# A change to a kernel

A Trainium2 kernel in raw Bass. Each change is traced through the code before it is run; then its result is given, and at the end why.

## The inputs

From the reference program:

~~~python
kernel_name = 'mk_flamingo_gated_d1_seqx_r8_6bb5d5'
~~~

The reference program's inputs, by name, type and shape:

~~~text
x: float32 [64, 128, 128]
ctx_1024: float32 [64, 77, 128]
mask_1x1xSxS2_ik0: int32 [1, 1, 128, 77]
g_xattn: float32 [1]
g_ffn: float32 [1]
L0_xattn_Wq: float32 [8, 8]
L0_xattn_Wk: float32 [8, 8]
L0_xattn_Wv: float32 [8, 8]
L0_xattn_Wo: float32 [128, 128]
L0_xattn_bo: float32 [128]
L0_ffn_shared_w1: float32 [256, 128]
L0_ffn_shared_w2: float32 [128, 256]
L0_ffn_expert_w1: float32 [8, 256, 128]
L0_ffn_expert_w2: float32 [8, 128, 256]
L0_ffn_router_w: float32 [8, 128]
L0_ffn_ln_gamma: float32 [128]
L0_ffn_ln_beta: float32 [128]
~~~

## The kernel

This version passes the check below. Parts that the changes do not touch are left out, as marked.

~~~python
import numpy as np
import concourse.bass as bass
from concourse import mybir
from contextlib import ExitStack
FP32 = mybir.dt.float32
BF16 = mybir.dt.bfloat16
I32 = mybir.dt.int32
FP32R = mybir.dt.float32r
ALU = mybir.AluOpType
ACT = mybir.ActivationFunctionType
AX = mybir.AxisListType
P = 128
B, SQ, D = 64, 128, 128
SK = 77
H = 16
HD = D // H
GH = 4
G = H // GH
GR = P // G
GK = GH * SK
SP = SK + 1
CH = 3
CR = GH * SP // CH
PIECES = 6
QB = 4
NQ = B // QB
XC = 8
QUANT = 14
E, F = 8, 256
FB = F // P
NE = E + 1
EPS = 1e-5
TOKENS = B * SQ
REGION = TOKENS + P
ROW = D + 4
NT = -(-(TOKENS // P + E - 1) // 12) * 12
LG = 384
RK = LG + 4 * 8
TOT = RK + 4 * 8
PARTS = 3
MR = P - SK
PAYS = 4
SLOTS = 6
NG = NT // 2 // SLOTS
MASKED = -1e20
BANK = 512
def ge(eng, sem, value):
    if not isinstance(value, int) or value > 0:
        eng.wait_ge(sem, value)
def build(nc, A):
    ctx = ExitStack()
    with ctx:
        def sb(name, shape, dt=FP32):
            return ctx.enter_context(nc.sbuf_tensor(name, shape, dt))
        def sem(name):
            return ctx.enter_context(nc.semaphore(name))
        PS = ctx.enter_context(nc.psum_tensor("PS", [P, 8, BANK], FP32))
        X = sb("X", [P, B, ROW])
        ctxq = sb("ctxq", [CR, 2, QB, CH, D])
        own = sb("own", [CR, CH, GR])
        ident = sb("ident", [P, P])
        identb = sb("identb", [P, P], BF16)
        ones = sb("ones", [P, P])
# ... lines 64 to 79 left out
        MT = sb("MT", [P, P])
        WVO = sb("WVO", [P, D])
# ... lines 82 to 86 left out
        gamma = sb("gamma", [P, 1])
        beta = sb("beta", [P, 1])
        w1n = sb("w1n", [P, NE, FB, D])
        w2n = sb("w2n", [P, NE, F])
        wabs = sb("wabs", [P, NE, FB])
        half = sb("half", [P, NE, FB])
        nhalf = sb("nhalf", [P, NE, FB])
        wabs2 = sb("wabs2", [P, NE])
        half2 = sb("half2", [P, NE])
        nhalf2 = sb("nhalf2", [P, NE])
        rw = sb("rw", [E, D])
        carrier = sb("carrier", [P, 1])
        RWT = sb("RWT", [P, E])
        st = sb("st", [P, B, 6])
        mv = sb("mv", [P, B, 2])
        ve = sb("ve", [P, B])
        sd = sb("sd", [P, B])
        rstd = sb("rstd", [P, B])
        nmr = sb("nmr", [P, B])
        xn = sb("xn", [P, QB, D])
        hx = sb("hx", [P, QB, D])
        bo_part = sb("bo_part", [P, 3, D], BF16)
        bo_rest = sb("bo_rest", [P, D])
        bo3 = sb("bo3", [P, D], BF16)
        xT = sb("xT", [P, 2, QB * P])
# ... lines 112 to 114 left out
        kbd = sb("kbd", [P, 2, QB, GH, SP])
        vm = sb("vm", [CR, 2, CH, G, GR])
        nm = sb("nm", [P, 2, H])
        nm_rest = sb("nm_rest", [P, H])
        nm3 = sb("nm3", [P, PARTS * H], BF16)
        shared = sb("shared", [P, 2 * G * CH * P])
        PT = shared[0:CR, :].rearrange("p (s g c) -> p s g c", s=2, g=G)
        rinv = sb("rinv", [P, P])
        oT = sb("oT", [P, P])
        lg = sb("lg", [P, B, E])
        lmax = sb("lmax", [P, B])
        eq = sb("eq", [P, QB, E])
        rank = sb("rank", [P, E])
# ... lines 128 to 131 left out
        topp = sb("topp", [P, B])
        hq = sb("hq", [P, BANK])
        veq = sb("veq", [P, QB])
        invq = sb("invq", [P, QB])
# ... lines 136 to 186 left out
        kp_psum, kp_copied, kbd_ready = sem("kp_psum"), sem("kp_copied"), sem("kbd_ready")
        maskpad_ready = sem("maskpad_ready")
        maskT_psum, maskT_copied = sem("maskT_psum"), sem("maskT_copied")
        scores_ready, max_ready = sem("scores_ready"), sem("max_ready")
        split_step, nm_split = sem("split_step"), sem("nm_split")
        nmT_psum, moving_ready = sem("nmT_psum"), sem("moving_ready")
        shifted, exp_done = sem("shifted"), sem("exp_done")
        pv_done, o_ready, proj_done, x1_done = sem("pv_done"), sem("o_ready"), sem("proj_done"), sem("x1_done")
        x1_stats, rinv_done = sem("x1_stats"), sem("rinv_done")
        h_ready, hT_psum, hT_copied, logits_done = sem("h_ready"), sem("hT_psum"), sem("hT_copied"), sem("logits_done")
        aggregated, logits_kept = sem("aggregated"), sem("logits_kept")
        root_step = sem("root_step")
        eq_ready, ranks_psum, pos_ready, tables_ready = (sem(x) for x in ("eq_ready", "ranks_psum", "pos_ready", "tables_ready"))
        rw_psum, rw_copied = sem("rw_psum"), sem("rw_copied")
        thresholds_ready, w2_scaled = sem("thresholds_ready"), sem("w2_scaled")
        sorted_out = [sem(f"sorted_out{k}") for k in range(PAYS)]
        pads_out, carried = sem("pads_out"), sem("carried")
        tile_in = [sem(f"tile_in{k}") for k in range(SLOTS)]
        xh_ready, tileT_psum, tileT_copied, h_part, split_done = (sem(x) for x in ("xh_ready", "tileT_psum", "tileT_copied", "h_part", "split_done"))
        zs_psum, zr_psum, silu_done, y_psum, y_sum, res_ready = (sem(x) for x in ("zs_psum", "zr_psum", "silu_done", "y_psum", "y_sum", "res_ready"))
        out_done = [sem(f"out_done{k}") for k in range(SLOTS)]
        block = ctx.enter_context(nc.Block())
        N_W = 8
        FIRST = B // XC
        @block.sync
        def _(sp):
            def load_x(c):
                n = B // XC
                sp.dma_start(X[:, c * n:(c + 1) * n, 0:D],
                             A["x"][c * n:(c + 1) * n].rearrange("b q d -> q b d")).then_inc(x_in[c], 16)
            def load_ctx(q, s):
                ge(sp, vm_ready, QB * (q - 1))
                for i in range(GH):
                    row, end = i * SP, i * SP + SK
                    while row < end:
                        c = row // CR
                        stop = min(end, (c + 1) * CR)
                        k = row - i * SP
                        sp.dma_start(ctxq[row - c * CR:stop - c * CR, s, :, c, :],
                                     A["ctx"][bass.ds(q * QB, QB), k:k + stop - row].rearrange("b k d -> k b d")).then_inc(ctx_in[s], 16)
                        row = stop
            def load_ctxp(q):
                ge(sp, ctxT_psum, q)
                sp.dma_start(ctxp[:], A["ctx"][q * QB:(q + 1) * QB].rearrange("b k d -> k b d")).then_inc(ctxp_in, 16)
# ... lines 231 to 257 left out
            def group(g, first=False):
                for k in range(SLOTS):
                    if not first:
                        sp.wait_ge(out_done[k], 32 * g)
                    for a in range(2):
                        row = sp.value_load(tile_row[0:1, bass.ds((g * SLOTS + k) * 2 + a, 1)], min_val=0, max_val=E * REGION)
                        sp.dma_start(tin[:, k, a, :], A["rows"][bass.ds(row, P), :]).then_inc(tile_in[k], 16)
            group(0, True)
            with sp.Fori(0, NG - 1) as gi:
                group(gi + 1)
# ... lines 268 to 270 left out
        def _(pool):
            n = [0]
            def step(ins):
                n[0] += 1
                ins.then_inc(pool_c, 1)
                pool.wait_ge(pool_c, n[0])
            def band(t, pattern, base_lo, base_hi, cm):
                step(nc.gpsimd.affine_select(out=t, in_=t, compare_op=ALU.is_ge, fill=0.0, base=base_lo,
                                             pattern=pattern, channel_multiplier=cm))
                step(nc.gpsimd.affine_select(out=t, in_=t, compare_op=ALU.is_ge, fill=0.0, base=base_hi,
                                             pattern=[[-s, c] for s, c in pattern], channel_multiplier=-cm))
            step(nc.gpsimd.memset(ident[:], 0.0))
            step(nc.gpsimd.affine_select(out=ident[:], in_=ident[:], compare_op=ALU.not_equal, fill=1.0,
                                         base=0, pattern=[[-1, P]], channel_multiplier=1))
            step(nc.gpsimd.memset(headsel[:], 1.0))
            band(headsel[:], [[-HD, H], [0, HD]], 0, HD - 1, 1)
            step(nc.gpsimd.memset(onesb[:], 1.0))
            step(nc.gpsimd.tensor_copy(identb[:], ident[:]))
            step(nc.gpsimd.memset(maskpad[:], 0.0))
            pool.sem_inc(masks_early, 1)
            step(nc.gpsimd.memset(ctxq[:], 0.0))
            pool.sem_inc(ctx_zeroed, 1)
            step(nc.gpsimd.memset(kbd[:], 0.0))
            step(nc.gpsimd.tensor_tensor(rowsel[:], headsel[:, 0:GH, 0], headsel[:, GH:2 * GH, 0], ALU.add))
            for g in (2, 3):
                step(nc.gpsimd.tensor_tensor(rowsel[:], rowsel[:], headsel[:, g * GH:(g + 1) * GH, 0], ALU.add))
            step(nc.gpsimd.memset(vm[:], 0.0))
            step(nc.gpsimd.memset(own[:], 1.0))
            for c in range(CH):
                band(own[:, c], [[-SP, GH], [0, HD]], CR * c, SK - 1 - CR * c, 1)
            for t, value in ((mhalf, -0.5), (threehalf, 1.5), (minus, -1.0), (var_scale, 1.0 + EPS), (var_add, EPS * EPS), (zeroq, 0.0)):
                step(nc.gpsimd.memset(t[:], value))
            def expand_keys(b):
                q, j = b // QB, b % QB
                pool.wait_ge(kp_copied, q + 1)
                ge(pool, shifted, 2 * (b - 2 * QB) + 2)
                nc.gpsimd.tensor_tensor(kbd[:, q % 2, j, :, 0:SK], kp[:, j].unsqueeze(1).broadcast_to([P, GH, SK]),
                                        rowsel[:].unsqueeze(2).broadcast_to([P, GH, SK]), ALU.mult).then_inc(kbd_ready, 1)
# ... lines 309 to 332 left out
            def two_heads(t, chunk, group_):
                return bass.AP(t.tensor, t.offset, [list(t.ap[0]), [chunk + HD, CH], [group_, G], [1, 2 * HD]])
            def make_vm(b):
                q, j = b // QB, b % QB
                if j == 0:
                    pool.wait_ge(ctx_in[q % 2], 16 * PIECES * (q // 2 + 1))
                ge(pool, pv_done, b - 1)
                nc.gpsimd.tensor_tensor(two_heads(vm[:, b % 2], P, GR), two_heads(ctxq[:, q % 2, j], D, GR),
                                        two_heads(own[:], GR, 0), ALU.mult).then_inc(vm_ready, 1)
            def split_max(b):
                pool.wait_ge(max_ready, 2 * b + 2)
                ge(pool, nmT_psum, b)
                nc.gpsimd.tensor_copy(nm3[:, 0:H], nm[:, b % 2]).then_inc(split_step, 1)
                pool.wait_ge(split_step, 3 * b + 1)
                nc.gpsimd.tensor_tensor(nm_rest[:], nm[:, b % 2], nm3[:, 0:H], ALU.subtract).then_inc(split_step, 1)
                pool.wait_ge(split_step, 3 * b + 2)
                nc.gpsimd.tensor_copy(nm3[:, H:2 * H], nm_rest[:]).then_inc(split_step, 1)
                pool.wait_ge(split_step, 3 * b + 3)
                nc.gpsimd.tensor_tensor(nm3[:, 2 * H:3 * H], nm_rest[:], nm3[:, H:2 * H], ALU.subtract).then_inc(nm_split, 1)
# ... lines 352 to 364 left out
            def row_of(idx):
                return bass.IndirectOffsetOnAxis(ap=idx.bitcast(mybir.dt.uint32), axis=0)
            def store_rows(b):
                pool.wait_ge(pos_ready, b // QB + 1)
                nc.gpsimd.indirect_dma_start(out=A["rows"][:, :], out_offset=row_of(pos_i[:, b:b + 1]),
                                             in_=X[:, b, :], in_offset=None).then_inc(sorted_out[b % PAYS], 16)
            for b in range(B + 3):
                q, j = b // QB, b % QB
                if j == 0 and q >= 2:
                    root(q - 2, 1)
                if 1 <= b < B + 1:
                    make_vm(b - 1)
                if b >= 1 and b + QB - 1 < B:
                    expand_keys(b + QB - 1)
                if j == 3 and q >= 1:
                    root(q - 1, 0)
                if q >= 4:
# ... lines 382 to 390 left out
            def carry(n):
                pool.wait_ge(carried, n + 1)
                nc.gpsimd.tensor_tensor(carrier[:], rank[:, 0:1], rank[:, 0:1], ALU.add).then_inc(carried, 1)
            nc.gpsimd.memset(carrier[:], 0.0).then_inc(carried, 1)
            def group(g):
                for k in range(SLOTS):
                    pool.wait_ge(res_ready, g * SLOTS + k + 1)
                    carry(g * SLOTS + k)
                    for a in range(2):
                        nc.gpsimd.indirect_dma_start(out=A["out"].rearrange("b q d -> (b q) d"),
                                                     out_offset=row_of(tin[:, k, a, ROW - 1:ROW]),
                                                     in_=res[:, k, a, :], in_offset=None,
                                                     bounds_check=TOKENS - 1, oob_is_err=False).then_inc(out_done[k], 16)
# ... lines 404 to 406 left out
        def _(dve):
            n = [0]
            def step(ins, signal=None):
                if signal is not None:
                    ins.then_inc(signal, 1)
                    dve.wait_ge(signal, 1)
                    return
                n[0] += 1
                ins.then_inc(dve_c, 1)
                dve.wait_ge(dve_c, n[0])
            def gather_stats(lo, hi):
                for b in range(lo, hi):
                    if b % (B // XC) == 0:
                        dve.wait_ge(x_in[b // (B // XC)], 16)
                    ins = nc.vector.bn_stats(st[:, b, :], X[:, b, 0:D])
                step(ins)
                for b in range(lo, hi):
                    ins = nc.vector.bn_aggr(mv[:, b, :], st[:, b, :])
                step(ins)
            def add_eps(of, nth):
                nc.vector.tensor_scalar(ve[:, of], mv[:, of, 1], EPS, None, ALU.add).then_inc(var_ready, 1)
                dve.wait_ge(var_ready, nth)
            def scales(of, nth):
                dve.wait_ge(sd_ready, nth)
                step(nc.vector.reciprocal(rstd[:, of], sd[:, of]))
                step(nc.vector.tensor_tensor(sd[:, of], rstd[:, of], rstd[:, of], ALU.mult))
                step(nc.vector.tensor_tensor(sd[:, of], sd[:, of], ve[:, of], ALU.mult))
                step(nc.vector.tensor_scalar(sd[:, of], sd[:, of], -0.5, 1.5, ALU.mult, ALU.add))
                step(nc.vector.tensor_tensor(rstd[:, of], rstd[:, of], sd[:, of], ALU.mult))
                step(nc.vector.tensor_scalar(rstd[:, of], rstd[:, of], seen[:], None, ALU.mult))
                nc.vector.scalar_tensor_tensor(nmr[:, of], mv[:, of, 0], -1.0, rstd[:, of], ALU.mult, ALU.mult).then_inc(stats_ready, 1)
                dve.wait_ge(stats_ready, nth)
# ... lines 439 to 445 left out
            step(nc.vector.tensor_scalar(maskpad[:, MR:P], mask_i[:], 0.0, MASKED, ALU.is_equal, ALU.mult), maskpad_ready)
            step(nc.vector.tensor_reduce(seen[:], maskneg[:, 0], AX.X, ALU.max))
            step(nc.vector.tensor_scalar(seen[:], seen[:], 0.0, None, ALU.is_equal))
            gather_stats(0, FIRST)
            add_eps(slice(0, FIRST), 1)
            dve.wait_ge(MT_psum, 1)
            step(nc.vector.tensor_copy(MT[:], PS[:, 1, 0:P]), MT_copied)
            scales(slice(0, FIRST), 1)
            dve.wait_ge(w_in, 16 * N_W)
            step(nc.vector.tensor_tensor(wv_bd[:], wv8[:].unsqueeze(1).broadcast_to([P, H, HD]), headsel[:], ALU.mult))
            dve.wait_ge(tanh_ready, 1)
            step(nc.vector.tensor_scalar(bo[:], bo[:], tgx[:], None, ALU.mult), bd_ready)
            dve.wait_ge(wo_psum, 1)
            step(nc.vector.tensor_copy(woT[:], PS[:, 0, 0:P]), wo_copied)
            dve.wait_ge(wvo_psum, 1)
            step(nc.vector.tensor_scalar(WVO[:], PS[:, 0, 0:D], tgx[:], None, ALU.mult))
            dve.wait_ge(rw_psum, 1)
            step(nc.vector.tensor_copy(RWT[:], PS[:, 4, 0:E]), rw_copied)
            def split_bias():
                step(nc.vector.tensor_copy(bo_part[:, 0], bo[:]))
                step(nc.vector.tensor_tensor(bo_rest[:], bo[:], bo_part[:, 0], ALU.subtract))
                step(nc.vector.tensor_copy(bo_part[:, 1], bo_rest[:]))
                step(nc.vector.tensor_tensor(bo_rest[:], bo_rest[:], bo_part[:, 1], ALU.subtract))
                step(nc.vector.tensor_copy(bo_part[:, 2], bo_rest[:]))
                step(nc.vector.tensor_scalar(bo3[:], bo_part[:, 0], ident[:, 0:1], None, ALU.mult))
                step(nc.vector.scalar_tensor_tensor(bo3[:], bo_part[:, 1], ident[:, 1:2], bo3[:], ALU.mult, ALU.add))
                step(nc.vector.scalar_tensor_tensor(bo3[:], bo_part[:, 2], ident[:, 2:3], bo3[:], ALU.mult, ALU.add), bo_ready)
            split_bias()
            def take_max(b, u):
                dve.wait_ge(scores_ready, 2 * b + u + 1)
                ge(dve, nm_split, b - 1)
                nc.vector.tensor_reduce(nm[:, b % 2, 2 * u * GH:2 * (u + 1) * GH].rearrange("p (g i) -> p g i", g=2),
                                        PS[:, 0:2, 0:GK].rearrange("p g (i k) -> p g i k", k=SK),
                                        AX.X, ALU.max, negate=True).then_inc(max_ready, 1)
            def normalise(b):
                dve.wait_ge(pv_done, b + 1)
                nc.vector.reciprocal(rinv[:], PS[:, 7, P:2 * P]).then_inc(rinv_done, 1)
                dve.wait_ge(rinv_done, b + 1)
                ge(dve, proj_done, b)
                nc.vector.tensor_tensor(oT[:], PS[:, 7, 0:P], rinv[:], ALU.mult).then_inc(o_ready, 1)
            def residual(b):
                dve.wait_ge(proj_done, b + 1)
                xb = X[:, b, 0:D]
                nc.vector.tensor_tensor(xb, xb, PS[:, 7, 2 * P:3 * P], ALU.add).then_inc(x1_done, 1)
                dve.wait_ge(x1_done, b + 1)
                nc.vector.bn_stats(st[:, bass.ds(b, 1), :].squeeze(1), xb).then_inc(x1_stats, 1)
            def aggregate(b):
                dve.wait_ge(x1_stats, b + 1)
                nc.vector.bn_aggr(mv[:, b, :], st[:, b, :]).then_inc(aggregated, 1)
            def quad_of(q):
                return slice(q * QB, (q + 1) * QB)
            shape = [P, QB, E]
            def best_logit(q, bank):
                step(nc.vector.tensor_reduce(lmax[:, quad_of(q)], PS[:, bank, LG:RK].rearrange("p (b e) -> p b e", e=E), AX.X, ALU.max))
                nc.vector.tensor_tensor(lg[:, quad_of(q)], PS[:, bank, LG:RK].rearrange("p (b e) -> p b e", e=E),
                                        lmax[:, quad_of(q)].unsqueeze(2).broadcast_to(shape), ALU.subtract).then_inc(top_ready, 1)
                dve.wait_ge(top_ready, q + 1)
            def mark_equals(q):
                step(nc.vector.tensor_tensor(eq[:], lg[:, quad_of(q)], zeroq[:].unsqueeze(2).broadcast_to(shape), ALU.is_equal))
                step(nc.vector.tensor_tensor(eq[:], eq[:], rank[:].unsqueeze(1).broadcast_to(shape), ALU.mult))
            def choose(q):
                step(nc.vector.tensor_reduce(best[:, quad_of(q)], eq[:], AX.X, ALU.max))
                nc.vector.tensor_tensor(eqb[:, quad_of(q)], eq[:], best[:, quad_of(q)].unsqueeze(2).broadcast_to(shape),
                                        ALU.is_equal).then_inc(eq_ready, 1)
            def read_ranks(q, bank):
                dve.wait_ge(ranks_psum, q + 1)
                step(nc.vector.tensor_tensor(place[:], PS[:, bank, RK:TOT].rearrange("p (b e) -> p b e", e=E),
                                             free_row[:, q % 2].unsqueeze(1).broadcast_to(shape), ALU.add))
                step(nc.vector.tensor_tensor(free_row[:, (q + 1) % 2], PS[:, bank, TOT:TOT + E], free_row[:, q % 2], ALU.add))
            def take_place(q):
                step(nc.vector.tensor_tensor(place[:], place[:], eqb[:, quad_of(q)], ALU.mult))
                step(nc.vector.tensor_reduce(pos[:, quad_of(q)], place[:], AX.X, ALU.add))
            def finish_rows(q):
                step(nc.vector.tensor_tensor(pos_i[:, quad_of(q)], pos[:, quad_of(q)], zeroq[:], ALU.add))
                dve.wait_ge(gexp_ready, q + 1)
                step(nc.vector.tensor_reduce(topp[:, quad_of(q)], gate[:], AX.X, ALU.add))
                nc.vector.reciprocal(X[:, quad_of(q), D + 2], topp[:, quad_of(q)]).then_inc(pos_ready, 1)
                dve.wait_ge(pos_ready, q + 1)
            def sum_sizes(e):
                step(nc.vector.tensor_reduce(wabs[:, e], w1n[:, e], AX.X, ALU.add, apply_absolute_value=True))
                step(nc.vector.tensor_reduce(wabs2[:, e:e + 1], w2n[:, e], AX.X, ALU.add, apply_absolute_value=True))
            def thresholds():
                step(nc.vector.tensor_scalar(wabs[:], wabs[:], 1.0 / D, 1e-5, ALU.mult, ALU.max))
                step(nc.vector.tensor_scalar(wabs2[:], wabs2[:], 1.0 / F, 1e-5, ALU.mult, ALU.max))
                for s_, hh, nh in ((wabs, half, nhalf), (wabs2, half2, nhalf2)):
                    step(nc.vector.tensor_scalar(hh[:], s_[:], 0.5, None, ALU.mult))
                    step(nc.vector.tensor_scalar(nh[:], s_[:], -0.5, None, ALU.mult))
                step(nc.vector.tensor_scalar(wabs2[:], wabs2[:], tgf[:], None, ALU.mult), thresholds_ready)
            def mark_negative(w, nh, e):
                step(nc.vector.tensor_tensor(neg[:].rearrange("p (b d) -> p b d", b=w.shape[1]), w,
                                             nh.broadcast_to(list(w.shape)), ALU.is_lt))
            def ternary_w1(e):
                for f in range(FB):
                    ins = nc.vector.scalar_tensor_tensor(w1n[:, e, f], w1n[:, e, f], half[:, e, f:f + 1], neg[:, f * D:(f + 1) * D],
                                                         ALU.is_gt, ALU.subtract)
                step(ins)
            def ternary_w2(e):
                nc.vector.scalar_tensor_tensor(w2n[:, e], w2n[:, e], half2[:, e:e + 1], neg[:],
                                               ALU.is_gt, ALU.subtract).then_inc(quantised, 1)
                dve.wait_ge(quantised, e + 1)
            def keep_wT(e):
                dve.wait_ge(wT_psum, e + 1)
                nc.vector.tensor_copy(W1T[:, e], PS[:, 2 + 2 * (e % 2), 0:F])
                nc.vector.tensor_copy(W2T[:, e], PS[:, 3 + 2 * (e % 2), 0:F]).then_inc(wT_copied, 1)
            for t in range(B + 3):
# ... lines 551 to 553 left out
                if t == 3 * QB:
                    dve.wait_ge(lists_ready, 1)
                    step(nc.vector.tensor_copy(free_row[:, 0], region0[:, 0:E]))
                if q >= 0 and j == 0:
                    dve.wait_ge(proj_done, t - 2)
                    best_logit(q, 7)
                if q >= 0 and j == 1:
                    choose(q)
                if q >= 0 and j == 2:
                    read_ranks(q, 7)
                if q >= 0 and j == 3:
                    finish_rows(q)
                if t >= 3:
# ... lines 567 to 578 left out
                if t < B:
                    take_max(t, 1)
                if q >= 0 and j == 0:
                    mark_equals(q)
                if q >= 0 and j == 2:
                    take_place(q)
                if t == QUANT:
# ... lines 586 to 597 left out
            for e in (0, 1, 2):
                keep_wT(e)
            for q, bank, copies in ((NQ - 2, 7, (3, 4)), (NQ - 1, 1, (7, 8))):
                dve.wait_ge(logits_done, q - (NQ - 3))
                best_logit(q, bank)
                mark_equals(q)
                choose(q)
# ... lines 605 to 625 left out
            step(nc.vector.tensor_tensor(cmp_t[:], num[:].unsqueeze(2).broadcast_to([P, NT, E]),
                                         tiles_of[:, c].unsqueeze(1).broadcast_to([P, NT, E]), ALU.is_ge))
            step(nc.vector.tensor_reduce(tile_f[:], cmp_t[:], AX.X, ALU.add))
            step(nc.vector.tensor_scalar(tile_e[:], tile_f[:], float(E - 1), None, ALU.min))
            step(nc.vector.tensor_tensor(cmp_t[:], cmp_t[:], gap[:].unsqueeze(1).broadcast_to([P, NT, E]), ALU.mult))
            step(nc.vector.tensor_reduce(tile_f[:], cmp_t[:], AX.X, ALU.add))
            step(nc.vector.scalar_tensor_tensor(tile_f[:], num[:], float(P), tile_f[:], ALU.mult, ALU.add))
            step(nc.vector.tensor_scalar(tile_row[:], tile_f[:], float(E * REGION), None, ALU.min))
            nc.vector.tensor_copy(pad_row_i[:, E:NE], region0[:, E:NE])
            step(nc.vector.tensor_copy(pad_row_i[:, 0:E], free_row[:, 0]), tables_ready)
            def normalise_tile(g, k):
                n = g * SLOTS + k
                dve.wait_ge(tile_in[k], 32 * (g + 1))
                ge(dve, tileT_psum, n - 1)
                for a in range(2):
                    ins = nc.vector.tensor_scalar(xh[:, k % 2, a], tin[:, k, a, 0:D], tin[:, k, a, D:D + 1],
                                                  tin[:, k, a, D + 1:D + 2], ALU.mult, ALU.add)
                ins.then_inc(xh_ready, 1)
# ... lines 644 to 656 left out
            def combine(g, k):
                n = g * SLOTS + k
                dve.wait_ge(y_psum, n + 1)
                y = PS[:, 4 + k % 2, :].rearrange("p (a w d) -> p a w d", a=2, w=2)
                nc.vector.tensor_tensor(res[:, k], tin[:, k, :, 0:D], y[:, :, 0], ALU.add).then_inc(y_sum, 1)
                dve.wait_ge(y_sum, n + 1)
                for a in range(2):
                    ins = nc.vector.scalar_tensor_tensor(res[:, k, a], y[:, a, 1], tin[:, k, a, D + 2:D + 3], res[:, k, a],
                                                         ALU.mult, ALU.add)
                ins.then_inc(res_ready, 1)
# ... lines 667 to 669 left out
            def group(g, first=False, last=False):
                for k in range(SLOTS):
# ... lines 672 to 681 left out
                    elif not first:
                        combine(g - 1, SLOTS - 1)
            group(0, first=True)
            with dve.Fori(0, NG - 2) as gi:
                group(gi + 1)
            group(NG - 1, last=True)
            combine(NG - 1, SLOTS - 1)
        @block.scalar
        def _(act):
# ... lines 691 to 702 left out
            def roots_of(of, nth):
                act.wait_ge(var_ready, nth)
                nc.scalar.activation(sd[:, of], ve[:, of], ACT.Sqrt).then_inc(sd_ready, 1)
            roots_of(slice(0, FIRST), 1)
            def normalised(to, b):
                return nc.scalar.activation(to[:, b % QB, :], X[:, b, 0:D], ACT.Identity, bias=nmr[:, b:b + 1], scale=rstd[:, b:b + 1])
            def make_xn(q, pair):
                if q == 2:
                    act.wait_ge(stats_ready, 2)
                if pair == 0:
                    ge(act, xT_psum, q)
                normalised(xn, QB * q + 2 * pair)
                ins = normalised(xn, QB * q + 2 * pair + 1)
                if pair == 1:
                    ins.then_inc(xn_ready, 1)
            def make_h(q, pair):
                if pair == 0:
                    act.wait_ge(root_step, 10 * q + 10)
                    ge(act, hT_psum, q)
                for b in (QB * q + 2 * pair, QB * q + 2 * pair + 1):
                    ins = nc.scalar.activation(hx[:, b % QB, :], X[:, b, 0:D], ACT.Identity, bias=X[:, b, D + 1:D + 2], scale=X[:, b, D:D + 1])
                if pair == 1:
                    ins.then_inc(h_ready, 1)
            def copy_h(q):
                act.wait_ge(hT_psum, q + 1)
                nc.scalar.activation(hq[:], PS[:, 6, :], ACT.Identity,
                                     bias=beta[:], scale=gamma[:]).then_inc(hT_copied, 1)
            def copy_xT(q):
                act.wait_ge(xT_psum, q + 1)
                ge(act, shifted, 2 * QB * (q - 1))
                nc.scalar.copy(xT[:, q % 2], PS[:, 6, :]).then_inc(xT_copied, 1)
            def copy_ctxT(q):
                act.wait_ge(ctxT_psum, q + 1)
                nc.scalar.copy(ctxT[:], PS[:, 6, 0:QB * SK]).then_inc(ctxT_copied, 1)
            def copy_kp(q):
                act.wait_ge(kp_psum, q + 1)
                ge(act, kbd_ready, QB * q)
                nc.scalar.copy(kp[:].rearrange("p j k -> p (j k)"), PS[:, 6, 0:QB * SK]).then_inc(kp_copied, 1)
            def copy_max(b):
                act.wait_ge(nmT_psum, b + 1)
                ge(act, shifted, 2 * b)
                nc.scalar.copy(moving[0:PARTS * H, :], PS[0:PARTS * H, 6, 0:P]).then_inc(moving_ready, 1)
            def exps(b, u):
                act.wait_ge(shifted, 2 * b + 2 - u)
                ge(act, pv_done, b - 1)
                nc.scalar.activation(PT[:, b % 2, 2 * u:2 * u + 2, :], PS[0:CR, 2 + 2 * u:4 + 2 * u, 0:CH * P], ACT.Exp,
                                     scale=float(1.0 / np.sqrt(HD))).then_inc(exp_done, 1)
# ... lines 750 to 754 left out
            act.wait_ge(maskT_psum, 1)
            nc.scalar.copy(moving[:], PS[:, 5, 0:P]).then_inc(maskT_copied, 1)
            act.wait_ge(maskT_copied, 1)
            copy_xT(0)
            act.wait_ge(w_in, 16 * N_W)
            nc.scalar.activation(tgx[:], gx[:], ACT.Tanh)
            nc.scalar.activation(tgf[:], gf[:], ACT.Tanh).then_inc(tanh_ready, 1)
            copy_ctxT(1)
            make_xn(1, 0)
            def exp_logits(q):
                act.wait_ge(top_ready, q + 1)
                ge(act, pos_ready, q)
                nc.scalar.activation(gate[:], lg[:, q * QB:(q + 1) * QB], ACT.Exp).then_inc(gexp_ready, 1)
            def scale_w2(e):
                act.wait_ge(quantised, e + 1)
                nc.scalar.activation(w2n[:, e], w2n[:, e], ACT.Identity, scale=wabs2[:, e:e + 1]).then_inc(w2_scaled, 1)
            for t in range(B + 3):
                q, j = t // QB, t % QB
                if 2 <= t < B + 2:
                    exps(t - 2, 0)
                if 1 <= t < B + 1:
                    copy_max(t - 1)
                if j == 0 and q + 1 < NQ:
                    copy_kp(q + 1)
                if j == 1 and q + 1 < NQ:
                    copy_xT(q + 1)
                if j == 2 and q + 2 < NQ:
                    copy_ctxT(q + 2)
                if j == 3 and 2 <= q < NQ:
                    copy_h(q - 2)
                if 1 <= t < B + 1:
# ... lines 786 to 788 left out
                if t == 4:
                    make_xn(2, 0)
                if j == 0 and q + 1 < NQ:
                    make_xn(q + 1, 1)
                if t > 3 and j == 3 and q + 2 < NQ:
                    make_xn(q + 2, 0)
                if j in (1, 2) and q >= 2:
                    make_h(q - 2, j - 1)
                if j == 1 and q >= 3:
                    exp_logits(q - 3)
                if QUANT + 2 * NE + 1 < t <= QUANT + 3 * NE + 1:
                    scale_w2(t - QUANT - 2 * NE - 2)
            copy_h(NQ - 2)
            exp_logits(NQ - 2)
            make_h(NQ - 1, 0)
            make_h(NQ - 1, 1)
            copy_h(NQ - 1)
            exp_logits(NQ - 1)
            def copy_tileT(g, k):
                n = g * SLOTS + k
                act.wait_ge(tileT_psum, n + 1)
                ge(act, split_done, n - 1)
                nc.scalar.activation(hT[:, k % 2], PS[:, 6, 0:2 * P], ACT.Identity,
                                     bias=beta[:], scale=gamma[:]).then_inc(tileT_copied, 1)
            def silus(g, k, experts):
                n = g * SLOTS + k
                s = k % 2
                act.wait_ge(zs_psum, n + 1)
                ge(act, y_psum, n - 1)
                for f in range(FB):
# ... lines 819 to 829 left out
            def group(g, last=False):
                experts = nc.values_load_multi_w_load_instructions(
                    tile_e[0:1, bass.ds(2 * SLOTS * g, 2 * SLOTS)], engines=[mybir.EngineType.Activation], min_val=0, max_val=E - 1,
                    skip_runtime_bounds_check_because="tile_e is a count of 0 or more, kept to E - 1 by a minimum")[1]
                for k in range(SLOTS):
                    if k < SLOTS - 1:
                        copy_tileT(g, k + 1)
                    elif not last:
                        copy_tileT(g + 1, 0)
                    silus(g, k, experts[2 * k:2 * k + 2])
            group(0)
            with act.Fori(0, NG - 2) as gi:
                group(gi + 1)
            group(NG - 1, last=True)
        @block.tensor
        def _(pe):
            def keep_busy(n):
                for _ in range(n):
                    nc.tensor.matmul(PS[:, 3, :], onesb[:], onesb[:].unsqueeze(1).broadcast_to([P, BANK // P, P]),
                                     start=True, stop=True)
            pe.wait_ge(masks_early, 1)
            keep_busy(6)
            pe.wait_ge(qk_ready, 1)
            nc.tensor.matmul(PS[:, 1, 0:P], wk_bd[:].rearrange("p h d -> p (h d)"),
                             wq_bd[:].rearrange("p h d -> p (h d)"), start=True, stop=True).then_inc(MT_psum, 1)
            def transpose_x(q):
                pe.wait_ge(xn_ready, q + 1)
                for j in range(QB):
                    ins = nc.tensor.transpose(PS[:, 6, j * P:(j + 1) * P], xn[:, j, :], ident[:])
                ins.then_inc(xT_psum, 1)
            def transpose_ctx(q):
                pe.wait_ge(ctxp_in, 16 * (q + 1))
                for j in range(QB):
                    ins = nc.tensor.transpose(PS[:, 6, j * SK:(j + 1) * SK], ctxp[:, j, :], ident[0:SK, 0:SK])
                ins.then_inc(ctxT_psum, 1)
            def project_keys(q):
                pe.wait_ge(ctxT_copied, q + 1)
                nc.tensor.matmul(PS[:, 6, 0:QB * SK], MT[:], ctxT[:], start=True, stop=True).then_inc(kp_psum, 1)
            def put_mask(b, u):
                ge(pe, max_ready, 2 * b + u)
                for v in range(2):
                    nc.tensor.matmul(PS[:, v, 0:GK], identb[:], maskneg[:].rearrange("p i k -> p (i k)"),
                                     start=True, stop=False)
            def scores(b, u):
                q, j = b // QB, b % QB
                if u == 0:
                    if j == 0:
                        pe.wait_ge(xT_copied, q + 1)
                    pe.wait_ge(kbd_ready, b + 1)
                for v in range(2):
                    g = 2 * u + v
                    r = slice(g * GR, (g + 1) * GR)
                    ins = nc.tensor.matmul(PS[:, v, 0:GK].rearrange("p (i k) -> p i k", k=SK), xT[r, q % 2, j * P:(j + 1) * P],
                                           kbd[r, q % 2, j, :, 0:SK], start=False, stop=True, tile_position=(g * GR, 0))
                ins.then_inc(scores_ready, 1)
            def transpose_max(b):
                pe.wait_ge(nm_split, b + 1)
                misc_free(b)
                nc.tensor.matmul(PS[0:PARTS * H, 6, 0:P], nm3[:], identb[:], start=True, stop=True).then_inc(nmT_psum, 1)
            def scores_of_pairs(b, u):
                q, j = b // QB, b % QB
                ge(pe, exp_done, 2 * b - u)
                for c in range(CH):
                    for g in (2 * u, 2 * u + 1):
                        r = slice(g * GR, (g + 1) * GR)
                        nc.tensor.matmul(PS[0:CR, 2 + g, c * P:(c + 1) * P],
                                         kbd[r, q % 2, j].rearrange("p i k -> p (i k)")[:, c * CR:(c + 1) * CR],
                                         xT[r, q % 2, j * P:(j + 1) * P], start=c == 0, stop=False,
                                         tile_position=(g * GR, 0), skip_group_check=True)
            def shift(b, u):
                pe.wait_ge(moving_ready, b + 1)
                if b == 0:
                    pe.wait_ge(pairs_ready, 1)
                    pe.wait_ge(maskT_copied, 1)
                for g in (2 * u, 2 * u + 1):
                    for c in range(CH):
                        ins = nc.tensor.matmul(PS[0:CR, 2 + g, c * P:(c + 1) * P],
                                               pairsel[:, g].rearrange("p i k -> p (i k)")[:, c * CR:(c + 1) * CR],
                                               moving[:], start=False, stop=c == CH - 1, skip_group_check=True)
                ins.then_inc(shifted, 1)
            def weigh(b):
                pe.wait_ge(exp_done, 2 * b + 2)
                ge(pe, o_ready, b)
                ge(pe, x1_done, b)
                for w, col in ((own[:], P), (vm[:, b % 2], 0)):
                    if col == 0:
                        pe.wait_ge(vm_ready, b + 1)
                    for c in range(CH):
                        for g in range(G):
                            ins = nc.tensor.matmul(PS[g * GR:(g + 1) * GR, 7, col:col + P], w[:, c, :] if col else w[:, c, g, :],
                                                   PT[:, b % 2, g, c * P:(c + 1) * P], start=c == 0, stop=c == CH - 1,
                                                   tile_position=(0, g * GR))
                ins.then_inc(pv_done, 1)
            def rank_rows(q, bank):
                pe.wait_ge(eq_ready, q + 1)
                of = [eqb[:, q * QB + i] for i in range(QB)]
                for i in range(QB - 1):
                    n = QB - 1 - i
                    nc.tensor.matmul(PS[:, bank, RK + (i + 1) * E:TOT].rearrange("p (b e) -> p b e", e=E), onesb[:],
                                     of[i].unsqueeze(1).broadcast_to([P, n, E]), start=i == 0, stop=False,
                                     skip_group_check=True)
                nc.tensor.matmul(PS[:, bank, RK:TOT], trib[:], eqb[:, q * QB:(q + 1) * QB].rearrange("p b e -> p (b e)"),
                                 start=False, stop=True, skip_group_check=True)
                for i in range(QB):
                    ins = nc.tensor.matmul(PS[:, bank, TOT:TOT + E], onesb[:], of[i], start=i == 0, stop=i == QB - 1,
                                           skip_group_check=True)
                return ins
            def project(b, logits_of=None, ranks_of=None):
                pe.wait_ge(o_ready, b + 1)
                ge(pe, x1_done, b)
                if b == 0:
                    pe.wait_ge(bo_ready, 1)
                nc.tensor.matmul(PS[:, 7, 2 * P:2 * P + D], oT[:], WVO[:], start=True, stop=False)
                ins = nc.tensor.matmul(PS[:, 7, 2 * P:2 * P + D], onesb[:], bo3[:], start=False, stop=True)
                if logits_of is not None:
                    ins = logits()
                if ranks_of is not None:
                    rank_rows(ranks_of, 7).then_inc(ranks_psum, 1)
                ins.then_inc(proj_done, 1)
            def transpose_h(q):
                pe.wait_ge(h_ready, q + 1)
                for j in range(QB):
                    ins = nc.tensor.transpose(PS[:, 6, j * P:(j + 1) * P], hx[:, j, :], ident[:])
                ins.then_inc(hT_psum, 1)
            def logits(bank=7):
                for j in range(QB):
                    ins = nc.tensor.matmul(PS[:, bank, LG + j * E:LG + (j + 1) * E],
                                           hq[:, j * P:(j + 1) * P], RWT[:], start=True, stop=True)
                return ins
            def misc_free(b):
                q, j = b // QB, b % QB
                if j == 0 and q + 1 < NQ:
                    pe.wait_ge(kp_copied, q + 2)
                if j == 1 and q + 1 < NQ:
                    pe.wait_ge(xT_copied, q + 2)
                if j == 2 and q + 2 < NQ:
                    pe.wait_ge(ctxT_copied, q + 3)
                if j == 3 and q >= 2:
                    pe.wait_ge(hT_copied, q - 1)
            def misc(b):
                q, j = b // QB, b % QB
                ge(pe, moving_ready, b)
                if j == 0 and q + 1 < NQ:
                    project_keys(q + 1)
                if j == 1 and q + 1 < NQ:
                    transpose_x(q + 1)
                if j == 2 and q + 2 < NQ:
                    transpose_ctx(q + 2)
                if j == 3 and q >= 2:
                    transpose_h(q - 2)
            pe.wait_ge(maskpad_ready, 1)
            nc.tensor.matmul(PS[:, 5, 0:P], maskpad[:], identb[:], start=True, stop=True).then_inc(maskT_psum, 1)
            transpose_ctx(0)
            pe.wait_ge(MT_copied, 1)
            project_keys(0)
# ... lines 985 to 988 left out
            pe.wait_ge(bd_ready, 1)
            nc.tensor.transpose(PS[:, 0, 0:P], wo_sb[:], ident[:]).then_inc(wo_psum, 1)
            pe.wait_ge(wo_copied, 1)
            nc.tensor.matmul(PS[:, 0, 0:P], wv_bd[:].rearrange("p h d -> p (h d)"), woT[:],
                             start=True, stop=True).then_inc(wvo_psum, 1)
            nc.tensor.transpose(PS[:, 4, 0:E], rw[:], ident[0:E, 0:E]).then_inc(rw_psum, 1)
            pe.wait_ge(rw_copied, 1)
            pe.wait_ge(xT_copied, 1)
            transpose_ctx(1)
            keep_busy(2)
            pe.wait_ge(ctxT_copied, 2)
            for t in range(B + 3):
# ... lines 1001 to 1006 left out
                if t >= 3:
                    q, j = t // QB - 3, t % QB
                    project(t - 3, q if q >= 0 and j == 0 else None, q if q >= 0 and j == 2 else None)
                if t < B:
                    misc(t)
                    put_mask(t, 1)
                if 1 <= t < B + 1:
                    shift(t - 1, 1)
                if t < B:
                    scores(t, 1)
                if 1 <= t < B + 1:
                    scores_of_pairs(t - 1, 0)
                if 2 <= t < B + 2:
                    weigh(t - 2)
                if 1 <= t < B + 1:
                    shift(t - 1, 0)
            def transpose_weights(e):
                if e == 0:
                    pe.wait_ge(exp_done, 2 * B)
                    pe.wait_ge(w2_scaled, NE)
                if e >= 2:
                    pe.wait_ge(wT_copied, e - 1)
                for f in range(FB):
                    nc.tensor.transpose(PS[:, 2 + 2 * (e % 2), f * P:(f + 1) * P], w1n[:, e, f, :], ident[:])
                for f in range(FB):
                    ins = nc.tensor.transpose(PS[:, 3 + 2 * (e % 2), f * P:(f + 1) * P],
                                              w2n[:, e, f * P:(f + 1) * P], ident[:])
                ins.then_inc(wT_psum, 1)
            pe.wait_ge(moving_ready, B)
            transpose_h(NQ - 2)
            for e in (0, 1, 2):
                transpose_weights(e)
            pe.wait_ge(hT_copied, NQ - 1)
            pe.wait_ge(x1_done, B)
            pe.wait_ge(top_ready, NQ - 2)
            logits(7).then_inc(logits_done, 1)
            for e in (3, 4):
                transpose_weights(e)
            rank_rows(NQ - 2, 0).then_inc(ranks_psum, 1)
            for e in (5, 6):
                transpose_weights(e)
            transpose_h(NQ - 1)
            pe.wait_ge(hT_copied, NQ)
            logits(1).then_inc(logits_done, 1)
            for e in (7, 8):
                transpose_weights(e)
            rank_rows(NQ - 1, 7).then_inc(ranks_psum, 1)
            def load_experts(first_tile, n):
                return nc.values_load_multi_w_load_instructions(
                    tile_e[0:1, bass.ds(first_tile, n)], engines=[mybir.EngineType.PE], min_val=0, max_val=E - 1,
                    skip_runtime_bounds_check_because="tile_e is a count of 0 or more, kept to E - 1 by a minimum")[1]
            def transpose_tile(g, k):
                n = g * SLOTS + k
                pe.wait_ge(xh_ready, n + 1)
                ge(pe, tileT_copied, n)
                for a in range(2):
                    ins = nc.tensor.transpose(PS[:, 6, a * P:(a + 1) * P], xh[:, k % 2, a], ident[:])
                ins.then_inc(tileT_psum, 1)
            def first_layer(g, k, experts):
# ... lines 1066 to 1099 left out
            def group(g, first=False, last=False):
# ... lines 1101 to 1103 left out
                for k in range(SLOTS):
# ... lines 1105 to 1111 left out
                    elif not first:
                        second_layer(g - 1, SLOTS - 1, before)
                return experts[2 * SLOTS - 2:]
            group(0, first=True)
            with pe.Fori(0, NG - 2) as gi:
                group(gi + 1)
            second_layer(NG - 1, SLOTS - 1, group(NG - 1, last=True))
NAMES = {"x": "x", "ctx": "ctx_1024", "mask": "mask_1x1xSxS2_ik0", "g_x": "g_xattn", "g_f": "g_ffn",
         "Wq": "L0_xattn_Wq", "Wk": "L0_xattn_Wk", "Wv": "L0_xattn_Wv", "Wo": "L0_xattn_Wo", "bo": "L0_xattn_bo",
         "sw1": "L0_ffn_shared_w1", "sw2": "L0_ffn_shared_w2", "ew1": "L0_ffn_expert_w1",
         "ew2": "L0_ffn_expert_w2", "rw": "L0_ffn_router_w", "gamma": "L0_ffn_ln_gamma", "beta": "L0_ffn_ln_beta"}
def kernel(**inputs):
# ... lines 1124 to 1127 left out
    for short, name in NAMES.items():
        a = np.ascontiguousarray(inputs[name])
        arrays[f"in_{short}"] = a
        args[short] = nc.dram_tensor(f"in_{short}", a.shape, mybir.dt.from_np(a.dtype), kind="ExternalInput").ap()
    args["out"] = nc.dram_tensor("out", (B, SQ, D), FP32, kind="ExternalOutput").ap()
    args["rows"] = nc.dram_tensor("rows", (E * REGION + P, ROW), FP32, kind="Internal").ap()
    build(nc, args)
    r = run_bass_kernel_spmd(nc, [arrays], core_ids=[0])
    return r.results[0]["out"]
~~~

## The check

Each version is built for the chip and then run in the instruction-level simulator with its race detector on. The run must end, and the outputs must be finite and agree with the reference within bounds. A version can fail by a data race, a semaphore race, a deadlock, NaN or inf, wrong values, a read of memory that it has not written, or a refusal by the build. The simulator fills memory that was never written with NaN and refuses most reads of bytes that still belong to an earlier tile. The race detector takes semaphore waits and drains, with what follows from them, as order. Queue order serves between TensorE's matmuls and transposes, except in the row-tile case below; on another engine it does not order a compute instruction's write after an earlier compute instruction's read, whatever the distance. It also counts as data races, when nothing orders them, two engines on one PSUM bank and 32-partition quadrant, reads included; two matmuls from different row tiles of one tiling mode into one bank and quadrant; and two Pool instructions in which different Q7 cores both read or both write the same 16 partitions, the cores being counted from each operand's start partition. A wait on an engine's compute instruction covers its earlier compute instructions. Most reads of SBUF or PSUM bytes last written under another tensor's name are refused, padding included.

## Change 1, to the kernel above

~~~diff
--- before.py
+++ after.py
@@ -35,7 +35,7 @@
 ROW = D + 4
 NT = -(-(TOKENS // P + E - 1) // 12) * 12
 LG = 384
-RK = LG + 4 * 8
+RK = LG
 TOT = RK + 4 * 8
 PARTS = 3
 MR = P - SK
@@ -96,7 +96,8 @@
         nhalf2 = sb("nhalf2", [P, NE])
         rw = sb("rw", [E, D])
         carrier = sb("carrier", [P, 1])
-        RWT = sb("RWT", [P, E])
+        RWT = sb("RWT", [P, GR])
+        lgT = sb("lgT", [P, P])
         st = sb("st", [P, B, 6])
         mv = sb("mv", [P, B, 2])
         ve = sb("ve", [P, B])
@@ -196,6 +197,7 @@
         h_ready, hT_psum, hT_copied, logits_done = sem("h_ready"), sem("hT_psum"), sem("hT_copied"), sem("logits_done")
         aggregated, logits_kept = sem("aggregated"), sem("logits_kept")
         root_step = sem("root_step")
+        lgT_psum, lgT_copied = sem("lgT_psum"), sem("lgT_copied")
         eq_ready, ranks_psum, pos_ready, tables_ready = (sem(x) for x in ("eq_ready", "ranks_psum", "pos_ready", "tables_ready"))
         rw_psum, rw_copied = sem("rw_psum"), sem("rw_copied")
         thresholds_ready, w2_scaled = sem("thresholds_ready"), sem("w2_scaled")
@@ -287,6 +289,7 @@
             step(nc.gpsimd.memset(onesb[:], 1.0))
             step(nc.gpsimd.tensor_copy(identb[:], ident[:]))
             step(nc.gpsimd.memset(maskpad[:], 0.0))
+            step(nc.gpsimd.memset(RWT[:], 0.0))
             pool.sem_inc(masks_early, 1)
             step(nc.gpsimd.memset(ctxq[:], 0.0))
             pool.sem_inc(ctx_zeroed, 1)
@@ -460,7 +463,7 @@
             dve.wait_ge(wvo_psum, 1)
             step(nc.vector.tensor_scalar(WVO[:], PS[:, 0, 0:D], tgx[:], None, ALU.mult))
             dve.wait_ge(rw_psum, 1)
-            step(nc.vector.tensor_copy(RWT[:], PS[:, 4, 0:E]), rw_copied)
+            step(nc.vector.tensor_copy(RWT[:, 0:E], PS[:, 4, 0:E]), rw_copied)
             def split_bias():
                 step(nc.vector.tensor_copy(bo_part[:, 0], bo[:]))
                 step(nc.vector.tensor_tensor(bo_rest[:], bo[:], bo_part[:, 0], ALU.subtract))
@@ -496,8 +499,8 @@
                 return slice(q * QB, (q + 1) * QB)
             shape = [P, QB, E]
             def best_logit(q, bank):
-                step(nc.vector.tensor_reduce(lmax[:, quad_of(q)], PS[:, bank, LG:RK].rearrange("p (b e) -> p b e", e=E), AX.X, ALU.max))
-                nc.vector.tensor_tensor(lg[:, quad_of(q)], PS[:, bank, LG:RK].rearrange("p (b e) -> p b e", e=E),
+                step(nc.vector.tensor_reduce(lmax[:, quad_of(q)], PS[:, bank, LG:LG + P].rearrange("p (b e) -> p b e", e=GR)[:, :, 0:E], AX.X, ALU.max))
+                nc.vector.tensor_tensor(lg[:, quad_of(q)], PS[:, bank, LG:LG + P].rearrange("p (b e) -> p b e", e=GR)[:, :, 0:E],
                                         lmax[:, quad_of(q)].unsqueeze(2).broadcast_to(shape), ALU.subtract).then_inc(top_ready, 1)
                 dve.wait_ge(top_ready, q + 1)
             def mark_equals(q):
@@ -727,6 +730,9 @@
                 act.wait_ge(hT_psum, q + 1)
                 nc.scalar.activation(hq[:], PS[:, 6, :], ACT.Identity,
                                      bias=beta[:], scale=gamma[:]).then_inc(hT_copied, 1)
+            def copy_lgT(q):
+                act.wait_ge(lgT_psum, q + 1)
+                nc.scalar.copy(lgT[:], PS[:, 6, 0:P]).then_inc(lgT_copied, 1)
             def copy_xT(q):
                 act.wait_ge(xT_psum, q + 1)
                 ge(act, shifted, 2 * QB * (q - 1))
@@ -770,6 +776,8 @@
                 nc.scalar.activation(w2n[:, e], w2n[:, e], ACT.Identity, scale=wabs2[:, e:e + 1]).then_inc(w2_scaled, 1)
             for t in range(B + 3):
                 q, j = t // QB, t % QB
+                if j == 0 and q >= 3:
+                    copy_lgT(q - 3)
                 if 2 <= t < B + 2:
                     exps(t - 2, 0)
                 if 1 <= t < B + 1:
@@ -799,10 +807,12 @@
                 if QUANT + 2 * NE + 1 < t <= QUANT + 3 * NE + 1:
                     scale_w2(t - QUANT - 2 * NE - 2)
             copy_h(NQ - 2)
+            copy_lgT(NQ - 2)
             exp_logits(NQ - 2)
             make_h(NQ - 1, 0)
             make_h(NQ - 1, 1)
             copy_h(NQ - 1)
+            copy_lgT(NQ - 1)
             exp_logits(NQ - 1)
             def copy_tileT(g, k):
                 n = g * SLOTS + k
@@ -942,7 +952,7 @@
                 nc.tensor.matmul(PS[:, 7, 2 * P:2 * P + D], oT[:], WVO[:], start=True, stop=False)
                 ins = nc.tensor.matmul(PS[:, 7, 2 * P:2 * P + D], onesb[:], bo3[:], start=False, stop=True)
                 if logits_of is not None:
-                    ins = logits()
+                    ins = logits(logits_of)
                 if ranks_of is not None:
                     rank_rows(ranks_of, 7).then_inc(ranks_psum, 1)
                 ins.then_inc(proj_done, 1)
@@ -951,11 +961,15 @@
                 for j in range(QB):
                     ins = nc.tensor.transpose(PS[:, 6, j * P:(j + 1) * P], hx[:, j, :], ident[:])
                 ins.then_inc(hT_psum, 1)
-            def logits(bank=7):
+            def logits_by_expert(q):
+                pe.wait_ge(hT_copied, q + 1)
                 for j in range(QB):
-                    ins = nc.tensor.matmul(PS[:, bank, LG + j * E:LG + (j + 1) * E],
-                                           hq[:, j * P:(j + 1) * P], RWT[:], start=True, stop=True)
-                return ins
+                    ins = nc.tensor.matmul(PS[j * GR:(j + 1) * GR, 6, 0:P], RWT[:], hq[:, j * P:(j + 1) * P],
+                                           start=True, stop=True, tile_position=(0, j * GR))
+                ins.then_inc(lgT_psum, 1)
+            def logits(q, bank=7):
+                pe.wait_ge(lgT_copied, q + 1)
+                return nc.tensor.transpose(PS[:, bank, LG:LG + P], lgT[:], ident[:])
             def misc_free(b):
                 q, j = b // QB, b % QB
                 if j == 0 and q + 1 < NQ:
@@ -969,6 +983,8 @@
             def misc(b):
                 q, j = b // QB, b % QB
                 ge(pe, moving_ready, b)
+                if j == 0 and q >= 3:
+                    pe.wait_ge(lgT_copied, q - 2)
                 if j == 0 and q + 1 < NQ:
                     project_keys(q + 1)
                 if j == 1 and q + 1 < NQ:
@@ -1018,6 +1034,8 @@
                     scores_of_pairs(t - 1, 0)
                 if 2 <= t < B + 2:
                     weigh(t - 2)
+                if t < B and t % QB == 3 and t >= 2 * QB:
+                    logits_by_expert(t // QB - 2)
                 if 1 <= t < B + 1:
                     shift(t - 1, 0)
             def transpose_weights(e):
@@ -1039,15 +1057,16 @@
             pe.wait_ge(hT_copied, NQ - 1)
             pe.wait_ge(x1_done, B)
             pe.wait_ge(top_ready, NQ - 2)
-            logits(7).then_inc(logits_done, 1)
+            logits_by_expert(NQ - 2)
+            logits(NQ - 2, 7).then_inc(logits_done, 1)
             for e in (3, 4):
                 transpose_weights(e)
             rank_rows(NQ - 2, 0).then_inc(ranks_psum, 1)
             for e in (5, 6):
                 transpose_weights(e)
             transpose_h(NQ - 1)
-            pe.wait_ge(hT_copied, NQ)
-            logits(1).then_inc(logits_done, 1)
+            logits_by_expert(NQ - 1)
+            logits(NQ - 1, 1).then_inc(logits_done, 1)
             for e in (7, 8):
                 transpose_weights(e)
             rank_rows(NQ - 1, 7).then_inc(ranks_psum, 1)
~~~

### Trace

1. Diff in order.
- RK becomes LG = 384, TOT = 416: rank and total columns move inside the bank holding the logits.
- RWT grows from [P, 8] to [P, 32]; new lgT [P, P] fp32.
- New semaphores lgT_psum, lgT_copied.
- Pool: memset of RWT before masks_early.
- DVE: RWT copy goes to columns 0:E; best_logit reads a [P, 4, 32] view at LG:LG+128, first 8 of each 32.
- ACT: copy_lgT reads PS bank 6, columns 0:128, all partitions; called first at t = 12, 16, ..., 64, then twice in the tail.
- PE: logits_by_expert writes bank 6 in four column tiles; logits transposes lgT into bank 7 (or 1) at 384:512.
- misc(b) gains a lgT_copied wait at j == 0.
- logits_by_expert is called after weigh at j == 3, t = 11, 15, ..., 63, and in the tail.

2. Shapes. Stationary RWT is [128, 32], moving is hq[:, j*128:(j+1)*128], and the output is [32, 128] at partitions 32j with tile (0, 32j). This matches the output's start partition. The transpose of lgT [128, 128] gives column 32j + e for block j and expert e, which is what best_logit's view picks. Columns 384:512 end exactly at the 512-element bank. Legal.

3. Who writes RWT columns 8:32? The Pool memset does, inside `step`, which waits for its own increment; then `pool.sem_inc(masks_early, 1)`. PE waits masks_early before anything, and rw_psum follows from PE, so the DVE copy `RWT[:, 0:E]` is behind the memset. PE reads after `pe.wait_ge(rw_copied, 1)`. Closed. `step` counts its own n, so the extra pool_c increment moves its own wait along.

4. Do ranks at 384:416 destroy logits still being read? rank_rows waits eq_ready q + 1, raised by choose(q), after best_logit(q) raised and waited top_ready. The reads are over. In reverse, does logits(q+1) land on ranks not yet read? read_ranks(q) runs in `step`s at DVE j == 2; project at the next j == 0 waits o_ready for its own block, and that block's normalise waits for a pv_done raised by weigh at the PE trip just before. For q = 0: read_ranks at t = 14, logits(1) in project(13) at t = 16, which waits o_ready 14 and x1_done 13. residual(12) raised the thirteenth x1_done; it waits proj_done 13, raised at PE t = 15, so it follows DVE's t = 14 part. Closed.

5. Accumulate bits. The first rank matmul has start=True and clears the bank's bits over all four quadrants. Trib then overwrites RK:RK+8, where the bits are clear, and adds over the rest, as the Trainium skill's PSUM page states. Old logit values at 384:392 are therefore replaced. The finished projection group in bank 7 accumulates nothing later. Closed.

6. lgT reuse: copy_lgT(q+1) waits lgT_psum q + 2, raised by PE after logits(q), which had read lgT. hq reuse: copy_h(q+1) waits hT_psum, raised after logits_by_expert(q) on PE. Both closed by TensorE order.

7. Bank 6 at the first trip. PE t = 11 (j = 3, q = 2): misc(11) runs transpose_h(0); ACT's copy_h(0) raises hT_copied to 1; after weigh(9), logits_by_expert(0) waits hT_copied 1 and writes bank 6, columns 0:128, partitions 0:128, lgT_psum = 1. The reader is ACT's copy_lgT(0), the first instruction of ACT's t = 12.

8. What does PE write to bank 6 next? The call to transpose_max is in left-out lines, but its place is bounded: misc(12) begins with `ge(pe, moving_ready, b)`, that is 12, and moving_ready 12 comes from copy_max(11), which waits nmT_psum 12, which transpose_max(11) raises. So transpose_max(11) must be issued before misc(12). It also waits nm_split 12, which needs scores(11, 1) and so, through max_ready 24, both halves of block 11. Its write is `PS[0:PARTS * H, 6, 0:P]`: partitions 0:48, columns 0:128, the very bytes of step 7.

9. Can transpose_max(11) come before logits_by_expert(0)? The visible body of t = 11 after scores(11, 1) has no such call, so it falls in the head of t = 12. Does it then wait for copy_lgT(0)? Its waits are nm_split 12 and misc_free(11). misc_free with j = 3, q = 2 does `pe.wait_ge(hT_copied, q - 1)`, value 1, already met before logits_by_expert. The new wait lgT_copied is in misc, at b = 12, after transpose_max(11). The diff adds none in misc_free or the left-out head.

10. Is there a transitive order? ACT runs copy_lgT(0), then exps(10, 0), then copy_max(11). An ordering signal must be raised by ACT at or after copy_lgT(0). copy_max(11) itself waits for transpose_max(11), so it is no help. That leaves exps(10, 0). ACT raises exp_done per block as u = 1, then u = 0, so exps(10, 1) makes 21 and exps(10, 0) makes 22. Before transpose_max(11), PE needs weigh(9): 20, and scores_of_pairs(11, 1): 2*11 - 1 = 21. Value 22 is waited by weigh(10) and scores_of_pairs(11, 0), both printed after misc(12).

11. Through Pool and DVE: nm_split 12 comes from split_max(11), waiting max_ready 24 and nmT_psum 11; take_max waits scores_ready 24 and nm_split. Pool's expand_keys waits kp_copied and shifted, make_vm waits pv_done. DVE's gexp_ready is from ACT t = 13. None carries ACT's t = 12 copy. The question in step 9 stays open: ACT's read of bank 6, partitions 0:48, and PE's write have no order.

12. Middle and last trips: the same at t = 16, 20, and at t = 64, where transpose_max(63) follows logits_by_expert(13) and misc(64) is not even called. So the pair recurs thirteen more times or so (a recount: q = 0 to 13 gives fourteen in all).

13. Does this hang? ACT has copy_lgT before copy_max; lgT_psum was raised on PE a trip earlier, so both can proceed. In the tail, logits_by_expert(14) waits hT_copied, logits waits lgT_copied 15, and transpose_h(15) follows. Clean.

14. Space: growth is 96 + 512 bytes per partition, small. No refusal shows.

15. Weighing: the one fault is in bank 6, where transpose_max(11) may overwrite quadrants 0 and 1 while or before copy_lgT(0) reads them. It is also an engine pair on one bank and quadrant. Missing order is the same on every schedule, even when timing leaves the values right. The forecast is a data race, first met at t = 12.

Verdict before the run: it fails with a data race (chance of passing: 6 in 100).

### Result

The version failed with a data race.

~~~text
PsumBankConflict: PSUM bank conflict (core 0): PE WRITE(PS) and the earlier Activation READ(PS) both use PSUM bank 6, partitions 0-31, and nothing orders them: the earlier instruction is Activation instruction #85 and engine PE is only synchronized with Activation instructions through #82.
Prior Instruction I-5028 : ACT TensorCopy wait:S[lgT_psum]>=1 out=[dt.float32@lgT_set:[[128, 128], [1, 128]]] in=[dt.float32@PS_set+3072:[[4096, 128], [1, 128]]]  update:S[lgT_copied]++1
Current Instruction I-7549 :  PE Matmult wait:S[hT_copied]>=1 out=[dt.float32@PS_set+3072:[[4096, 48], [1, 128]]] in=[dt.bfloat16@identb_set:[[128, 128], [1, 128]], dt.bfloat16@nm3_set:[[48, 128], [1, 48]]] start_tensor_calc=True stop_tensor_calc=True tile_size=(128, 64) tile_position=(0, 0)  update:S[nmT_psum]++1
~~~

## Trying a fix

Steps 8 to 11 found it. I-7549 is transpose_max(11), 48 partitions of bank 6; I-5028 is copy_lgT(0), Activation #85, while PE knows only #82. Its `hT_copied`>=1 is misc_free's wait; at j == 3 that must become `lgT_copied`, covering all fourteen such trips.

~~~diff
--- before.py
+++ after.py
@@ -980,5 +980,5 @@
                     pe.wait_ge(ctxT_copied, q + 3)
                 if j == 3 and q >= 2:
-                    pe.wait_ge(hT_copied, q - 1)
+                    pe.wait_ge(lgT_copied, q - 1)
             def misc(b):
                 q, j = b // QB, b % QB
~~~

transpose_max(11) now waits lgT_copied 1, and transpose_max(63) waits 14, the count after copy_lgT(13). The old hT_copied order is implied, since logits_by_expert already waited for it. ACT issues copy_lgT before copy_max, and lgT_psum comes a PE trip earlier, so no cycle shows. In the tail, logits already waits before transpose_h(15). What remains is a dependency in left-out lines or a hidden numeric or routing fault; a pass is likely. Chance of passing: 86 in 100.

The patched version passed the check.

The run confirms that the `lgT_copied` wait in `misc_free` orders the pair and that no second fault shows in the simulator; the patched version was not run on a chip. It cures the fault and adds no order beyond what is needed. It gives up the overlap of `transpose_max` with `copy_lgT` at those trips. The wait left in `misc` is redundant: `moving_ready` already implies it.

## Why change 1 failed

The rule comes from the Trainium skill's PSUM page: two engines on one bank and quadrant need order. Before the change the `hT_copied` wait sufficed, because `copy_h` was then the last reader of bank 6 before `transpose_max`. A chip would be exposed too (not run): an overlap gives colliding reads, and a late copy takes the max rows instead of logits.

The trace in hindsight. Steps 8 to 10 decided it, and their conclusion holds. Step 9 is wrong to speak of a single new `lgT_copied` wait, in `misc`: `logits(0)`, called by `project(9)` at t = 12, also waits for `lgT_copied` 1, before `misc(12)`. That wait too comes after `transpose_max(11)`, which is issued in the left-out head of the trip, so it does not protect the copy. Recounted: `exp_done` 20, 21 and 22, `max_ready` 24, and t = 12 to 64 in fours gives fourteen pairs. Steps 9 and 10 rested on left-out lines for the calls of `transpose_max`, `scores_of_pairs(11, 1)` and `exps(10, 1)`; the first run confirms that no hidden wait orders the copy before `transpose_max(11)`. The patched version's pass supports the closures of steps 2 to 6 in the simulator, and step 13's finding of no hang.

To carry over. When a change adds a second write and copy to a shared PSUM bank after an existing one, check that the next access by another engine to the same bank and quadrant is ordered after the new reader, by its own wait or through a chain of others; a wait placed after the next writer does not protect the reader from it.
